# A change to a kernel

A Trainium2 kernel in Tile for eight cores. Each change is traced through the code before it is run; then its result is given, and at the end why.

## The inputs

From the reference program:

~~~python
kernel_name = 'mk_sandwich_d1_jaxref_r8_7fdab2'
~~~

The reference program's inputs, by name, type and shape, before any split over the cores:

~~~text
L0_attn_x: bfloat16 [16, 256, 128]
L0_attn_W_attn: bfloat16 [384, 128]
L0_attn_W_proj: bfloat16 [128, 128]
L0_attn_lora_attn_A: bfloat16 [128, 64]
L0_attn_lora_attn_B: bfloat16 [64, 384]
L0_attn_lora_proj_A: bfloat16 [128, 64]
L0_attn_lora_proj_B: bfloat16 [64, 128]
L0_attn_bn_gamma: bfloat16 [384]
L0_attn_bn_beta: bfloat16 [384]
L0_ffn_gate_w: bfloat16 [16, 128]
L0_ffn_Wg: bfloat16 [16, 512, 128]
L0_ffn_Wu: bfloat16 [16, 512, 128]
L0_ffn_Wd: bfloat16 [16, 128, 512]
L0_ffn_Sg: bfloat16 [256, 128]
L0_ffn_Su: bfloat16 [256, 128]
L0_ffn_Sd: bfloat16 [128, 256]
~~~

## The kernel

This version passes the check below.

~~~python
import numpy as np
import ml_dtypes
import concourse.bass as bass
from concourse import mybir
from concourse.libnrt import PhysicalAddress, get_dma_mask_from_physical, logical_to_physical_core_id
BF = mybir.dt.bfloat16
F32 = mybir.dt.float32
I32 = mybir.dt.int32
U32 = mybir.dt.uint32
F16 = mybir.dt.float16
A = mybir.AluOpType
ACT = mybir.ActivationFunctionType
X = mybir.AxisListType.X
G = [list(range(8))]
ALL = ("core_a", "core_b", "hbm")
EPS = 1e-5
NP = 4
BASE = 0x2F800000
def input_shard_spec():
    return {
        "L0_attn_x": (ALL, None, None),
        "L0_ffn_Wg": (ALL, None, None),
        "L0_ffn_Wu": (ALL, None, None),
        "L0_ffn_Wd": (ALL, None, None),
    }
def _consts():
    bf = {}
    fp = {}
    hf = {}
    p = np.arange(128)
    e, k, c = p // 64, (p % 64) // 4, p % 4
    col = np.arange(32)
    bf["cmask"] = np.where(p[None, :] <= p[:, None], 0.0, -1e30)
    bf["ones"] = np.ones((128, 128))
    bf["tri"] = (p[:, None] < p[None, :]).astype(np.float32)
    bf["off"] = np.full((128, 2), -16.5)
    mD = ((e[:, None] == col[None] // 16) & (k[:, None] == col[None] % 16)).astype(np.float32)
    bf["mD"] = np.concatenate([mD, np.zeros((128, 2))], axis=1)
    bf["mA"] = -0.5 * bf["mD"]
    bf["diag"] = (p[:, None] % 4 == np.repeat(np.arange(4), 16)[None]).astype(np.float32)
    hf["ident"] = np.eye(128)
    for h in range(2):
        rep = np.zeros((128, 128))
        for q in range(128):
            rep[(2 * c[q] + h) * 2 + e[q], q] = 1
        hf["rep%d" % h] = rep
    for r in range(4):
        hf["rr%d" % r] = ((p[:, None] // 4 == p[None, :] % 32) & (p[None, :] // 32 == r)).astype(np.float32)
    j32 = np.arange(32)
    hf["iota16"] = np.tile(np.repeat(np.arange(16) * 32, 32)[None], (128, 1))
    hf["iota32"] = np.tile(np.repeat(np.arange(32) - 15.5, 4)[None], (128, 1))
    hf["tval"] = np.tile((32 * p[:, None] + j32[None] - 2048), (1, 16))
    hf["c512"] = np.full((128, 16), 512.0)
    hf["ones"] = np.ones((128, 128))
    w = [float(2 ** (24 - 4 * i)) for i in range(NP)]
    fp["thr0"] = (BASE + (k * w[0]).astype(np.int64)).astype(np.int32).view(np.float32)[:, None]
    for i in range(NP):
        own = (e[:, None] == col[None] // 16) & (col[None] % 16 > 0)
        fp["wt%d" % i] = np.concatenate([np.where(own, w[i], 0.0), BASE + (k * w[1])[:, None] + np.zeros((128, 1)), (k * (w[min(i + 1, NP - 1)] - w[i]) * (i > 0))[:, None]], axis=1)
        for n in range(2):
            own = (col[None] // 16 == n) & (col[None] % 16 > 0) & (p[:, None] >= 0)
            fp["wl%d%d" % (n, i)] = np.concatenate([np.where(own, w[i], 0.0), np.full((128, 1), float(BASE))], axis=1)
    fp["one"] = np.ones((128, 32))
    return bf, fp, hf
def _pack(d, dt):
    offs, cols, o = {}, [], 0
    for k, v in d.items():
        offs[k] = (o, v.shape[1])
        cols.append(v)
        o += v.shape[1]
    return offs, np.concatenate(cols, axis=1).astype(dt)
def kernel(tc, ins, outs):
    nc = tc.nc
    V, S, P, T = nc.vector, nc.scalar, nc.gpsimd, nc.tensor
    ET = mybir.EngineType
    bfd, fpd, hfd = _consts()
    boff, barr = _pack(bfd, ml_dtypes.bfloat16)
    foff, farr = _pack(fpd, np.float32)
    hoff, harr = _pack(hfd, np.float16)
    hcd = nc.inline_tensor(harr, name="chf")
    idd = nc.inline_tensor(np.eye(128).astype(ml_dtypes.bfloat16), name="cid")
    bcd = nc.inline_tensor(barr, name="cbf")
    fcd = nc.inline_tensor(farr, name="cfp")
    x = ins["L0_attn_x"]
    out = outs[0]
    with tc.sbuf_pool(name="s", bufs=1) as sp, tc.psum_pool(name="ps", bufs=1) as pp, tc.tile_pool(
        name="dr", bufs=1, space=bass.MemoryType.DRAM
    ) as dp, tc.manual_schedule(engines={ET.PE, ET.Activation, ET.DVE, ET.Pool}):
        def sb(shape, dt, name):
            return sp.tile(shape, dt, name=name)
        def ps(name, shape, dt=F32):
            return pp.tile(shape, dt, name=name, tag="ps", bufs=8)
        def sync_dep(inst, on, reason):
            tc.add_manual_dep(inst, on.ins.name, mybir.DependencyInfo(mybir.DependencyClass.Sync, mybir.DependencyReason.DATA), reason=reason)
        la = sb([128, 2, 64], BF, "la")
        lb = sb([64, 512], BF, "lb")
        idt = sb([128, 128], BF, "idt")
        ident = idt[:]
        zt = sb([128, 1024], BF, "zt")
        V.memset(zt[:, 0:512].bitcast(I32), 0)
        P.dma_start(out=idt[:], in_=idd[:])
        S.preload_act_table_set("natural_log_exp_and_others")
        S.dma_start(out=lb[:, 0:384], in_=ins["L0_attn_lora_attn_B"][:])
        xt = sb([128, 4, 128], BF, "xt")
        for b in range(2):
            nc.sync.dma_start(out=xt[:, 2 * b : 2 * b + 2], in_=x[b].rearrange("(t p) d -> p t d", p=128))
        nc.sync.dma_start(out=la[:, 0, :], in_=ins["L0_attn_lora_attn_A"][:])
        w3 = sb([128, 384], BF, "w3")
        nc.sync.dma_start(out=w3[:], in_=ins["L0_attn_W_attn"].rearrange("(i b) c -> i (b c)", b=3))
        wp = sb([128, 128], BF, "wp")
        nc.sync.dma_start(out=wp[:], in_=ins["L0_attn_W_proj"][:])
        nc.sync.dma_start(out=la[:, 1, :], in_=ins["L0_attn_lora_proj_A"][:])
        nc.sync.dma_start(out=lb[:, 384:512], in_=ins["L0_attn_lora_proj_B"][:])
        gw = sb([16, 128], BF, "gw")
        nc.sync.dma_start(out=gw[:], in_=ins["L0_ffn_gate_w"][:])
        sgn = sb([128, 2, 2, 128], BF, "sgn")
        nc.sync.dma_start(out=sgn[:, 0], in_=ins["L0_ffn_Sg"].rearrange("(c i) d -> i c d", i=128))
        nc.sync.dma_start(out=sgn[:, 1], in_=ins["L0_ffn_Su"].rearrange("(c i) d -> i c d", i=128))
        sdn = sb([128, 256], BF, "sdn")
        nc.sync.dma_start(out=sdn[:], in_=ins["L0_ffn_Sd"][:])
        cb = sb(list(barr.shape), BF, "cb")
        nc.sync.dma_start(out=cb[:], in_=bcd[:])
        gb = sb([128, 2, 3], BF, "gb")
        late = []
        late.append(nc.sync.dma_start(out=gb[:, 0, :], in_=ins["L0_attn_bn_gamma"].rearrange("(b p) -> p b", p=128)))
        late.append(nc.sync.dma_start(out=gb[:, 1, :], in_=ins["L0_attn_bn_beta"].rearrange("(b p) -> p b", p=128)))
        late = []
        wgn = sb([128, 2, 2, 4, 128], BF, "wgn")
        late.append(nc.sync.dma_start(out=wgn[:, 0], in_=ins["L0_ffn_Wg"].rearrange("e (c i) d -> i e c d", i=128)))
        late.append(nc.sync.dma_start(out=wgn[:, 1], in_=ins["L0_ffn_Wu"].rearrange("e (c i) d -> i e c d", i=128)))
        wdn = sb([128, 2, 512], BF, "wdn")
        late.append(nc.sync.dma_start(out=wdn[:], in_=ins["L0_ffn_Wd"].rearrange("e d i -> d e i")))
        ch = sb(list(harr.shape), F16, "ch")
        late.append(nc.sync.dma_start(out=ch[:], in_=hcd[:]))
        cf = sb(list(farr.shape), F32, "cf")
        late.append(nc.sync.dma_start(out=cf[:], in_=fcd[:]))
        hD = dp.tile([4096, 128], BF, name="hD")
        eD = [dp.tile([4096, 128], BF, name="eD%d" % e) for e in range(2)]
        P.memset(zt[:, 512:1024].bitcast(I32), 0)
        ya = sb([128, 8, 4, 128], BF, "ya")
        P.memset(ya[:].rearrange("p r t d -> p (r t d)").bitcast(I32), 0)
        for z_ in eD:
            late.append(nc.sync.dma_start(out=z_[:].rearrange("(p t) d -> p (t d)", p=128).rearrange("p (u f) -> p u f", f=1024), in_=zt[:].unsqueeze(1).to_broadcast([128, 4, 1024])))
        def B(n):
            o, w = boff[n]
            return cb[:, o : o + w]
        def F(n):
            o, w = foff[n]
            return cf[:, o : o + w]
        def H(n):
            o, w = hoff[n]
            return ch[:, o : o + w]
        epsc = sb([128, 1], F32, "epsc")
        V.memset(epsc[:], EPS)
        def stats(src, n, name):
            st = sb([128, n, 6], F32, name + "st")
            mv = sb([128, n, 2], F32, name + "mv")
            for i in range(n):
                V.bn_stats(out=st[:, i, :], in_=src(i))
            for i in range(n):
                V.bn_aggr(out=mv[:, i, :], in_=st[:, i, :])
            return mv
        def rsqrt(var_ap, n, name, bias):
            ln = sb([128, n], F32, name + "ln")
            rs = sb([128, n], F32, name + "rs")
            S.activation(out=ln[:], in_=var_ap, func=ACT.Ln, bias=bias)
            S.activation(out=rs[:], in_=ln[:], func=ACT.Exp, scale=-0.5)
            return rs
        def warm(n):
            w_ = ps("warm", [128, 512])
            for _ in range(n):
                T.matmul(w_[:], lhsT=zt[:, 0:128], rhs=zt[:, 0:512], start=True, stop=True)
        warm(8)
        xn = sb([128, 4, 128], BF, "xn")
        xnT = sb([128, 512], BF, "xnT")
        laT = sb([64, 2, 128], BF, "laT")
        laT_p = ps("laT_p", [64, 128], BF)
        T.transpose(laT_p[:], la[:, 0, :], ident)
        mv1 = [None, None]
        rs1 = [None, None]
        for b in range(2):
            mv1[b] = stats(lambda i: xt[:, 2 * b + i, :], 2, "l1%d" % b)
            rs1[b] = rsqrt(mv1[b][:, :, 1], 2, "l1%d" % b, epsc[:])
            if b == 0:
                S.copy(out=laT[:, 0, :], in_=laT_p[:])
        xnT_p = [ps("xnT_p%d" % b, [128, 2, 128], BF) for b in range(2)]
        def ln1(b):
            for i in range(2):
                t = 2 * b + i
                V.tensor_scalar(out=xn[:, t, :], in0=xt[:, t, :], scalar1=mv1[b][:, i, 0:1], scalar2=rs1[b][:, i : i + 1], op0=A.subtract, op1=A.mult)
                T.transpose(xnT_p[b][:, i, :], xn[:, t, :], ident)
        wT_p = ps("wT_p", [128, 3, 128])
        wT = sb([128, 384], BF, "wT")
        def wm(b):
            T.matmul(wT_p[:, b, :], lhsT=w3[:, b * 128 : (b + 1) * 128], rhs=ident, start=True, stop=False)
            T.matmul(wT_p[:, b, :], lhsT=lb[:, b * 128 : (b + 1) * 128], rhs=laT[:, 0, :], start=False, stop=True)
        warm(1)
        ln1(0)
        S.copy(out=xnT[:, 0:256], in_=xnT_p[0][:].rearrange("p a b -> p (a b)"))
        wm(0)
        wm(1)
        wm(2)
        ln1(1)
        S.copy(out=wT[:].rearrange("c (i b) -> c b i", b=3), in_=wT_p[:])
        V.tensor_copy(out=xnT[:, 256:512], in_=xnT_p[1][:].rearrange("p a b -> p (a b)"))
        xa = [ps("xa%d" % b, [128, 512]) for b in range(3)]
        bst = sb([128, 18], F32, "bst")
        for b in range(3):
            T.matmul(xa[b][:], lhsT=wT[:, b * 128 : (b + 1) * 128], rhs=xnT[:], start=True, stop=True)
            V.bn_stats(out=bst[:, b * 6 : (b + 1) * 6], in_=xa[b][:])
        bsa = sb([128, 8, 18], F32, "bsa")
        with tc.collective(replica_groups=G, shared_outs=[bsa[:]], sems=1) as cc:
            inc = cc.remote_dma_broadcast_einops(bsa[:], bst[:], remote_sem=cc.sems[0], repeat="R p f -> S p R f")
            cc.wait_inc(cc.sems[0], inc, acquire=[bsa[:]])
        laT_q = ps("laT_q", [64, 128], BF)
        T.transpose(laT_q[:], la[:, 1, :], ident)
        S.copy(out=laT[:, 1, :], in_=laT_q[:])
        gwT_p = ps("gwT_p", [128, 16], BF)
        T.transpose(gwT_p[:], gw[:], ident[0:16, 0:16])
        wmT_p = ps("wmT_p", [128, 128])
        T.matmul(wmT_p[:], lhsT=wp[:], rhs=ident, start=True, stop=False)
        T.matmul(wmT_p[:], lhsT=lb[:, 384:512], rhs=laT[:, 1, :], start=False, stop=True)
        wmT = sb([128, 128], BF, "wmT")
        S.copy(out=wmT[:], in_=wmT_p[:])
        gwT = sb([128, 16], BF, "gwT")
        S.copy(out=gwT[:], in_=gwT_p[:])
        w2_p = ps("w2_p", [128, 128])
        T.matmul(w2_p[:], lhsT=wp[:], rhs=wmT[:], start=True, stop=True)
        w2T = sb([128, 128], BF, "w2T")
        S.copy(out=w2T[:], in_=w2_p[:])
        sT = sb([128, 2, 256], BF, "sT")
        t_ = ps("tsg", [128, 4, 128], BF)
        for m in range(2):
            for c in range(2):
                T.transpose(t_[:, 2 * m + c, :], sgn[:, m, c, :], ident)
        S.copy(out=sT[:].rearrange("p a b -> p (a b)"), in_=t_[:].rearrange("p a b -> p (a b)"))
        sdT = sb([128, 2, 128], BF, "sdT")
        t_ = ps("tsd", [128, 2, 128], BF)
        for c in range(2):
            T.transpose(t_[:, c, :], sdn[:, c * 128 : (c + 1) * 128], ident)
        S.copy(out=sdT[:], in_=t_[:])
        warm(9)
        bmv = sb([128, 3, 2], F32, "bmv")
        for b in range(3):
            got = V.bn_aggr(out=bmv[:, b, :], in_=bsa[:, :, b * 6 : (b + 1) * 6])
        for d_ in late:
            sync_dep(d_.ins, got, "after the statistics exchange")
        bln = sb([128, 3], F32, "bln")
        brs = sb([128, 3], F32, "brs")
        bsc = sb([128, 3], F32, "bsc")
        bbi = sb([128, 3], F32, "bbi")
        S.activation(out=bln[:], in_=bmv[:, :, 1], func=ACT.Ln, bias=epsc[:])
        S.activation(out=brs[:], in_=bln[:], func=ACT.Exp, scale=-0.5)
        bmg = sb([128, 3], F32, "bmg")
        V.scalar_tensor_tensor(out=bmg[:], in0=bmv[:, :, 0], scalar=-1.0, in1=gb[:, 0, :], op0=A.mult, op1=A.mult)
        V.tensor_tensor(out=bsc[:], in0=gb[:, 0, :], in1=brs[:], op=A.mult)
        for b in range(3):
            V.scalar_tensor_tensor(out=bbi[:, b : b + 1], in0=bmg[:, b : b + 1], scalar=brs[:, b : b + 1], in1=gb[:, 1, b : b + 1], op0=A.mult, op1=A.add)
        qkv = [sb([128, 512], BF, "qkv%d" % b) for b in range(3)]
        qT, kT, vT = qkv
        for b in range(2):
            hb = slice(b * 256, b * 256 + 256)
            S.activation(out=qT[:, hb], in_=xa[0][:, hb], func=ACT.Identity, scale=bsc[:, 0:1], bias=bbi[:, 0:1])
            V.tensor_scalar(out=kT[:, hb], in0=xa[1][:, hb], scalar1=bsc[:, 1:2], scalar2=bbi[:, 1:2], op0=A.mult, op1=A.add)
        S.activation(out=vT[:], in_=xa[2][:], func=ACT.Identity, scale=bsc[:, 2:3], bias=bbi[:, 2:3])
        scale = 128.0 ** -0.5
        mx = sb([128, 4], F32, "mx")
        nb = sb([128, 4], F32, "nb")
        l = sb([128, 4], F32, "l")
        pr = [sb([128, 384], BF, "pr%d" % b) for b in range(2)]
        sc = [ps("sc%d" % b, [128, 384]) for b in range(2)]
        for b in range(2):
            t0, t1 = slice(b * 256, b * 256 + 128), slice(b * 256 + 128, b * 256 + 256)
            T.matmul(sc[b][:, 0:128], lhsT=qT[:, t1], rhs=kT[:, t0], start=True, stop=True)
            for o, t in ((128, t1), (256, t0)):
                T.matmul(sc[b][:, o : o + 128], lhsT=qT[:, t], rhs=kT[:, t], start=True, stop=False)
                T.matmul(sc[b][:, o : o + 128], lhsT=ident, rhs=B("cmask"), start=False, stop=True)
        for b in range(2):
            V.reduce_max(out=mx[:, 2 * b + 1 : 2 * b + 2], in_=sc[b][:, 0:256], axis=X)
            V.reduce_max(out=mx[:, 2 * b : 2 * b + 1], in_=sc[b][:, 256:384], axis=X)
            V.tensor_scalar(out=nb[:, 2 * b : 2 * b + 2], in0=mx[:, 2 * b : 2 * b + 2], scalar1=-scale, scalar2=None, op0=A.mult)
        v2_p = ps("v2_p", [128, 4, 128])
        for i in range(4):
            T.matmul(v2_p[:, i, :], lhsT=vT[:, i * 128 : (i + 1) * 128], rhs=w2T[:], start=True, stop=True)
        v2 = sb([128, 4, 128], BF, "v2")
        V.tensor_copy(out=v2[:], in_=v2_p[:])
        el2 = sb([128, 4], F32, "el2")
        for b in range(2):
            S.activation(out=pr[b][:, 0:256], in_=sc[b][:, 0:256], func=ACT.Exp, scale=scale, bias=nb[:, 2 * b + 1 : 2 * b + 2], accum_out=l[:, 2 * b + 1 : 2 * b + 2])
            S.activation(out=pr[b][:, 256:384], in_=sc[b][:, 256:384], func=ACT.Exp, scale=scale, bias=nb[:, 2 * b : 2 * b + 1], accum_out=l[:, 2 * b : 2 * b + 1])
        x1 = sb([128, 4, 128], F32, "x1")
        xp = sb([128, 4, 128], F32, "xp")
        h = sb([128, 4, 128], BF, "h")
        hT = sb([128, 512], BF, "hT")
        z_p = [None, None]
        for b in range(2):
            pT_p = ps("pT_p%d" % b, [128, 3, 128], BF)
            for i in range(3):
                T.transpose(pT_p[:, i, :], pr[b][:, i * 128 : (i + 1) * 128], ident)
            pT = sb([128, 3, 128], BF, "pT%d" % b)
            (S.copy if b else V.tensor_copy)(out=pT[:], in_=pT_p[:])
            z_p[b] = ps("z_p%d" % b, [128, 2, 128])
            T.matmul(z_p[b][:, 0, :], lhsT=pT[:, 2, :], rhs=v2[:, 2 * b, :], start=True, stop=True)
            T.matmul(z_p[b][:, 1, :], lhsT=pT[:, 0, :], rhs=v2[:, 2 * b, :], start=True, stop=False)
            T.matmul(z_p[b][:, 1, :], lhsT=pT[:, 1, :], rhs=v2[:, 2 * b + 1, :], start=False, stop=True)
        V.scalar_tensor_tensor(out=el2[:], in0=l[:], scalar=EPS, in1=l[:], op0=A.mult, op1=A.mult)
        wT_all = sb([128, 2, 2, 512], BF, "wT_all")
        wdT = sb([128, 2, 4, 128], BF, "wdT")
        def prep_t(n):
            t_ = ps("tw%d" % n, [128, 4, 128], BF)
            for c in range(4):
                T.transpose(t_[:, c, :], wgn[:, n // 2, n % 2, c, :] if n < 4 else wdn[:, n - 4, c * 128 : (c + 1) * 128], ident)
            return t_
        def prep_c(n, t_):
            S.copy(out=wT_all[:, n // 2, n % 2, :] if n < 4 else wdT[:, n - 4].rearrange("p a b -> p (a b)"), in_=t_[:].rearrange("p a b -> p (a b)"))
        mv2, rs2, mv3, rs3 = [None] * 2, [None] * 2, [None] * 2, [None] * 2
        st = [[sb([128, 2, 6], F32, "st%d%d" % (k, b)) for b in range(2)] for k in range(2)]
        mv = [[sb([128, 2, 2], F32, "mv%d%d" % (k, b)) for b in range(2)] for k in range(2)]
        def bn(k, b):
            for i in range(2):
                V.bn_stats(out=st[k][b][:, i, :], in_=z_p[b][:, i, :] if k == 0 else xp[:, 2 * b + i, :])
        def ag(k, b):
            for i in range(2):
                V.bn_aggr(out=mv[k][b][:, i, :], in_=st[k][b][:, i, :])
            if k == 0:
                hb = slice(b * 2, b * 2 + 2)
                V.tensor_tensor(out=el2[:, hb], in0=el2[:, hb], in1=mv[0][b][:, :, 1], op=A.add)
                rs2[b] = rsqrt(el2[:, hb], 2, "l2%d" % b, 0.0)
            else:
                rs3[b] = rsqrt(mv[1][b][:, :, 1], 2, "l3%d" % b, epsc[:])
        def xpo(b):
            for i in range(2):
                V.scalar_tensor_tensor(out=xp[:, 2 * b + i, :], in0=z_p[b][:, i, :], scalar=rs2[b][:, i : i + 1], in1=xt[:, 2 * b + i, :], op0=A.mult, op1=A.add)
        lg = ps("lg", [128, 4, 16])
        def ho(b, eng):
            hT_p = ps("hT_p%d" % b, [128, 2, 128], BF)
            for i in range(2):
                t = 2 * b + i
                V.tensor_scalar(out=h[:, t, :], in0=xp[:, t, :], scalar1=mv[1][b][:, i, 0:1], scalar2=rs3[b][:, i : i + 1], op0=A.subtract, op1=A.mult)
                T.transpose(hT_p[:, i, :], h[:, t, :], ident)
            eng(out=hT[:, b * 256 : b * 256 + 256], in_=hT_p[:].rearrange("p a b -> p (a b)"))
            for i in range(2):
                t = 2 * b + i
                T.matmul(lg[:, t, :], lhsT=hT[:, t * 128 : (t + 1) * 128], rhs=gwT[:], start=True, stop=True)
        bn(0, 0)
        ag(0, 0)
        w0, w1 = prep_t(0), prep_t(1)
        prep_c(0, w0)
        prep_c(1, w1)
        bn(0, 1)
        xpo(0)
        ag(0, 1)
        bn(1, 0)
        ag(1, 0)
        xpo(1)
        ho(0, S.copy)
        w2, w3_ = prep_t(2), prep_t(3)
        bn(1, 1)
        ag(1, 1)
        prep_c(2, w2)
        prep_c(3, w3_)
        ho(1, V.tensor_copy)
        for b in range(2):
            m2r = sb([128, 2], F32, "m2r%d" % b)
            P.tensor_tensor(out=m2r[:], in0=mv[0][b][:, :, 0], in1=rs2[b][:], op=A.mult)
            for i in range(2):
                t = 2 * b + i
                P.tensor_scalar(out=x1[:, t, :], in0=xp[:, t, :], scalar1=m2r[:, i : i + 1], scalar2=0.0, op0=A.subtract, op1=A.add)
        xD = dp.tile([512, 128], F32, name="xD")
        x1q = sb([128, 4, 128], F32, "x1q")
        gm = sb([128, 4], F32, "gm")
        V.reduce_max(out=gm[:], in_=lg[:], axis=X)
        ge = sb([128, 4, 16], F32, "ge")
        V.tensor_tensor(out=ge[:], in0=lg[:], in1=gm[:].unsqueeze(2).to_broadcast([128, 4, 16]), op=A.subtract)
        S.activation(out=ge[:], in_=ge[:], func=ACT.Exp)
        gs = sb([128, 4], F32, "gs")
        V.reduce_sum(out=gs[:], in_=ge[:], axis=X)
        V.reciprocal(out=gs[:], in_=gs[:])
        g2 = sb([128, 4, 16], F16, "g2")
        V.scalar_tensor_tensor(out=g2[:], in0=ge[:], scalar=2.0**-20, in1=gs[:].unsqueeze(2).to_broadcast([128, 4, 16]), op0=A.max, op1=A.mult)
        scT_p = [ps("scT_p%d" % i, [16, 256], F16) for i in range(2)]
        for i in range(4):
            T.transpose(scT_p[i // 2][:, (i % 2) * 128 : (i % 2) * 128 + 128], g2[:, i, :], H("ident"))
        scT = sb([16, 512], F16, "scT")
        S.copy(out=scT[:, 0:256], in_=scT_p[0][:])
        V.tensor_copy(out=scT[:, 256:512], in_=scT_p[1][:])
        xr = sb([16, 512], F16, "xr")
        xrv = xr[:].rearrange_multi_partition("(r a) f -> r a f", r=8)
        with tc.collective(replica_groups=G, shared_outs=[xr[:]], sems=1) as cc:
            inc = cc.remote_dma_broadcast_einops(xrv, scT[:], remote_sem=cc.sems[0], rearrange="R (S a) f -> S R a f")
            cc.wait_inc(cc.sems[0], inc, acquire=[xr[:]])
        w4, w5 = prep_t(4), prep_t(5)
        prep_c(4, w4)
        prep_c(5, w5)
        sD = dp.tile([16, 512], F16, name="sD")
        nc.sync.dma_start(out=sD[:], in_=xr[:])
        sth = sb([128, 2, 32], F16, "sth")
        for a in range(2):
            nc.sync.dma_start(out=sth[:, a, :], in_=sD[:].rearrange("(r a) (p j) -> a r p j", a=2, j=32)[a])
        Xh = [ps("Xh%d" % i, [128, 512]) for i in range(2)]
        for i in (1, 0):
            T.matmul(Xh[i][:], lhsT=H("rep%d" % i)[0:16, :], rhs=xr[:], start=True, stop=True)
        xst = nc.sync.dma_start(out=xD[:].rearrange("(t p) d -> p t d", p=128), in_=x1[:])
        nc.sync.dma_start(out=x1q[:].rearrange("p (b j) d -> p b (j d)", b=2), in_=xD[:].rearrange("(b p j) d -> p b (j d)", b=2, j=2))
        cD = sb([128, 1], BF, "cD")
        cA = sb([128, 1], BF, "cA")
        jD = sb([128, 512], BF, "jD")
        jA = sb([128, 512], BF, "jA")
        jF = sb([128, 34], F32, "jF")
        need = 511.5 - 2048.0
        thr = F("thr0")
        lo = sb([128, 2], I32, "lo")
        bs_p = [ps("bs_p%d" % e, [128, 2]) for e in range(2)]
        cn = [None] * NP
        def both(i):
            for e in range(2):
                V.scalar_tensor_tensor(out=jF[:, 0:33], in0=cn[i][:, 0:33], scalar=need, in1=F("wl%d%d" % (e, i)), op0=A.is_ge, op1=A.mult, accum_out=lo[:, e : e + 1] if i == NP - 1 else F("wl%d%d" % (e, i + 1))[:, 32:33])
        for i in range(NP):
            with nc.allow_low_precision(reason="counts are small integers"):
                S.activation(out=jA[:], in_=Xh[1][:], func=ACT.Sign, scale=-1.0, bias=thr, accum_out=cA[:])
                V.tensor_scalar(out=jD[:], in0=Xh[0][:], scalar1=thr, scalar2=-256.0, op0=A.is_ge, op1=A.add, accum_out=cD[:])
            if 0 < i < NP - 1:
                V.tensor_copy(out=F("wt%d" % i)[:, 32:33], in_=thi[:])
            if i:
                both(i - 1)
            if i == NP - 1:
                with tc.collective(replica_groups=G, shared_outs=[hD[:]], sems=1) as cc:
                    inc = cc.remote_dma_broadcast_einops(hD[:], h[:], remote_sem=cc.sems[0], repeat="R p t d -> S (R t p) d")
                    cc.wait_inc(cc.sems[0], inc, acquire=[hD[:]])
            cn[i] = ps("cn%d" % i, [128, 34])
            T.matmul(cn[i][:], lhsT=cA[:].to_broadcast([128, 128]), rhs=B("mA"), start=True, stop=False)
            T.matmul(cn[i][:], lhsT=cD[:].to_broadcast([128, 128]), rhs=B("mD"), start=False, stop=True)
            if i < NP - 1:
                thi = sb([128, 1], I32, "thr%d" % i)
                thr = thi[:].bitcast(F32)
                V.scalar_tensor_tensor(out=jF[:], in0=cn[i][:], scalar=need, in1=F("wt%d" % i), op0=A.is_ge, op1=A.mult, accum_out=thi[:])
        both(NP - 1)
        lov = lo[:].bitcast(F32)
        sg_p = [[ps("sg_p%d" % c, [128, 512]), ps("su_p%d" % c, [128, 512])] for c in range(2)]
        def shared_in(c):
            for m in range(2):
                T.matmul(sg_p[c][m][:], lhsT=sT[:, m, c * 128 : (c + 1) * 128], rhs=hT[:], start=True, stop=True)
        rt = [sb([128, 2], BF, "rt%d" % e) for e in range(2)]
        mk = [sb([128, 2, 32], F32, "mk%d" % e) for e in range(2)]
        cs = [sb([128, 2, 32], F32, "cs%d" % e) for e in range(2)]
        sl = [sb([128, 32], F32, "sl%d" % e) for e in range(2)]
        hi = [sb([128, 32], F16, "hi%d" % e) for e in range(2)]
        lo5 = [sb([128, 32], F16, "lo5%d" % e) for e in range(2)]
        MAGIC = 1.5 * 2.0**28
        def marks(e):
            T.matmul(bs_p[e][:], lhsT=B("ones")[0:1, :], rhs=B("off")[0:1, :], start=True, stop=False)
            with nc.allow_low_precision(reason="counts are small integers"):
                V.tensor_scalar(out=mk[e][:, 0, :], in0=sth[:, e, :], scalar1=lov[:, e : e + 1], scalar2=0.0, op0=A.is_gt, op1=A.add, accum_out=rt[e][:, 0:1])
                V.scalar_tensor_tensor(out=mk[e][:, 1, :], in0=sth[:, e, :], scalar=lov[:, e : e + 1], in1=mk[e][:, 0, :], op0=A.is_ge, op1=A.subtract, accum_out=rt[e][:, 1:2])
            T.matmul(bs_p[e][:, 1:2], lhsT=B("ones"), rhs=rt[e][:, 0:1], start=False, stop=False)
            T.matmul(bs_p[e][:], lhsT=B("tri"), rhs=rt[e][:], start=False, stop=True)
        def scan(e, k):
            V.tensor_tensor_scan(out=cs[e][:, k, :], data0=F("one"), data1=mk[e][:, k, :], initial=bs_p[e][:, k : k + 1], op0=A.mult, op1=A.add)
        def s_mul(e):
            V.tensor_tensor(out=cs[e][:], in0=cs[e][:], in1=mk[e][:], op=A.mult)
        def s_add(e):
            V.tensor_tensor(out=sl[e][:], in0=cs[e][:, 0, :], in1=cs[e][:, 1, :], op=A.add)
        def s_hi(e):
            V.tensor_scalar(out=hi[e][:], in0=sl[e][:], scalar1=MAGIC, scalar2=MAGIC, op0=A.add, op1=A.subtract)
        def s_lo(e):
            V.tensor_tensor(out=lo5[e][:], in0=sl[e][:], in1=hi[e][:], op=A.subtract)
        oA = [sb([128, 16, 32], F16, "oA%d" % e) for e in range(2)]
        oB = [sb([128, 8, 32, 4], F16, "oB%d" % e) for e in range(2)]
        vv = [[sb([128, 16, 32], F16, "vv%d%d" % (e, v)) for v in range(2)] for e in range(2)]
        ws = sb([128, 2, 4], F32, "ws")
        idx = sb([128, 2, 4], U32, "idx")
        xg = sb([128, 2, 4, 128], BF, "xg")
        def h_a(e):
            V.tensor_tensor(out=oA[e][:], in0=H("iota16").rearrange("p (a b) -> p a b", b=32), in1=hi[e][:].unsqueeze(1).to_broadcast([128, 16, 32]), op=A.is_equal)
        def h_b(e):
            V.tensor_tensor(
                out=oB[e][:],
                in0=H("iota32").rearrange("p (n a) -> p n a", a=4).unsqueeze(1).to_broadcast([128, 8, 32, 4]),
                in1=lo5[e][:].rearrange("p (g a) -> p g a", a=4).unsqueeze(2).to_broadcast([128, 8, 32, 4]),
                op=A.is_equal,
            )
        def h_v(e, v):
            V.tensor_tensor(out=vv[e][v][:], in0=oA[e][:], in1=(sth[:, e, :].unsqueeze(1).to_broadcast([128, 16, 32]) if v else H("tval").rearrange("p (a b) -> p a b", b=32)), op=A.mult)
        cps = [[sb([128, 4, 16], F16, "cps%d%d" % (e, v)) for v in range(2)] for e in range(2)]
        def compact(e, v):
            cp = ps("cp%d%d" % (e, v), [128, 64])
            for g in range(8):
                T.matmul(cp[:], lhsT=oB[e][:, g].rearrange("p n a -> p (n a)"), rhs=vv[e][v][:, :, 4 * g : 4 * g + 4].rearrange("p h a -> p a h"), start=g == 0, stop=g == 7)
            V.tensor_tensor(out=cps[e][v][:].rearrange("p a h -> p (a h)"), in0=cp[:], in1=B("diag"), op=A.mult)
        def spread(e, v):
            cq = ps("cq%d%d" % (e, v), [128, 4, 4])
            if v == 0:
                T.matmul(cq[:].rearrange("p a i -> p (a i)"), lhsT=H("ones")[0:1, :], rhs=H("c512")[0:1, :], start=True, stop=False)
            for r in range(4):
                T.matmul(cq[:], lhsT=H("rr%d" % r), rhs=cps[e][v][:].rearrange("p a (i r) -> p a i r", r=4)[:, :, :, r], start=v == 1 and r == 0, stop=r == 3)
            with nc.allow_low_precision(reason="exact integers"):
                V.reduce_sum(out=(ws if v else idx)[:, e, :], in_=cq[:].rearrange("p a i -> p i a"), axis=X)
        def gather(e):
            for i in range(4):
                P.indirect_dma_start(out=xg[:, e, i, :], out_offset=None, in_=hD[:], in_offset=bass.IndirectOffsetOnAxis(ap=idx[:, e, i : i + 1], axis=0))
        marks(0)
        marks(1)
        shared_in(0)
        shared_in(1)
        gu_s = []
        for c in range(2):
            gg = sb([128, 512], BF, "sgg%d" % c)
            S.activation(out=gg[:], in_=sg_p[c][0][:], func=ACT.Gelu)
            uu = sb([128, 512], BF, "suu%d" % c)
            S.copy(out=uu[:], in_=sg_p[c][1][:])
            gu_s.append((gg, uu))
        warm(3)
        scan(0, 0)
        scan(0, 1)
        scan(1, 0)
        s_mul(0)
        scan(1, 1)
        s_add(0)
        s_hi(0)
        s_mul(1)
        s_lo(0)
        h_a(0)
        h_b(0)
        h_v(0, 0)
        s_add(1)
        s_hi(1)
        s_lo(1)
        compact(0, 0)
        h_a(1)
        spread(0, 0)
        gather(0)
        warm(2)
        h_b(1)
        h_v(1, 0)
        h_v(0, 1)
        compact(1, 0)
        warm(1)
        spread(1, 0)
        gather(1)
        h_v(1, 1)
        compact(0, 1)
        warm(1)
        spread(0, 1)
        shs = sb([128, 2, 512], BF, "shs")
        scat = [[], []]
        xgT = sb([128, 8, 128], BF, "xgT")
        xs = sb([128, 8, 128], BF, "xs")
        hh = [sb([128, 4, 128], BF, "hh%d" % k) for k in range(8)]
        def trans(k):
            xgT_p = ps("xgT_p%d" % k, [128, 128], BF)
            T.transpose(xgT_p[:], xg[:, k // 4, k % 4, :], ident)
            V.tensor_copy(out=xgT[:, k, :], in_=xgT_p[:])
        gus = []
        def gu(k):
            g_p = ps("g_p%d" % k, [128, 4, 128])
            u_p = ps("u_p%d" % k, [128, 4, 128])
            for m, d_ in ((0, g_p), (1, u_p)):
                for c in range(4):
                    T.matmul(d_[:, c, :], lhsT=wT_all[:, m, k // 4, c * 128 : (c + 1) * 128], rhs=xgT[:, k, :], start=True, stop=True)
                if m == 0 and k < 7:
                    trans(k + 1)
            gg = sp.tile([128, 4, 128], BF, name="gg%d" % k, tag="gg", bufs=3)
            S.activation(out=gg[:], in_=g_p[:], func=ACT.Gelu)
            gus.append((gg, u_p))
        def gu_x(k):
            V.tensor_tensor(out=hh[k][:], in0=gus[k][0][:], in1=gus[k][1][:], op=A.mult)
        def eo(k):
            d_ = ps("eo_p%d" % k, [128, 128])
            for c in range(4):
                T.matmul(d_[:], lhsT=hh[k][:, c, :], rhs=wdT[:, k // 4, c, :], start=c == 0, stop=c == 3)
            w = ws[:, k // 4, k % 4 : k % 4 + 1]
            S.activation(out=xs[:, k, :], in_=d_[:], func=ACT.Copy, scale=w)
        def scatter(k):
            e = k // 4
            s_ = P.indirect_dma_start(out=eD[e][:], out_offset=bass.IndirectOffsetOnAxis(ap=idx[:, e, k % 4 : k % 4 + 1], axis=0), in_=xs[:, k, :], in_offset=None)
            for o_ in scat[e]:
                tc.declare_no_dep(from_inst=s_.ins, to_inst=o_.ins, reason="the rows of one expert's slots are distinct tokens")
            scat[e].append(s_)
        rc = sb([128, 2, 8, 4, 128], BF, "rc")
        def after(n0, insts):
            for i_ in nc.cur_bb.bb.instructions[n0:]:
                if "RemoteDMA" in type(i_).__name__:
                    for s_ in insts:
                        sync_dep(i_, s_, "all rows are in place")
        for k in range(10):
            if k == 0:
                trans(0)
            if k < 8:
                gu(k)
            if 1 <= k <= 8:
                gu_x(k - 1)
            if k >= 2:
                eo(k - 2)
            if k == 0:
                compact(1, 1)
            if k == 1:
                spread(1, 1)
        for c in range(2):
            V.tensor_tensor(out=shs[:, c, :], in0=gu_s[c][0][:], in1=gu_s[c][1][:], op=A.mult)
        for k in range(6):
            scatter(k)
        with tc.collective(replica_groups=G, shared_outs=[rc[:], ya[:]], sems=12) as cc:
            incs = [[None] * 4 for _ in range(2)]
            def send(e, t):
                n0 = len(nc.cur_bb.bb.instructions)
                src = eD[e][:].rearrange("(S b p j) d -> b j S p d", b=2, p=128, j=2)[t // 2, t % 2]
                incs[e][t] = cc.remote_dma_broadcast_einops(rc[:, e, :, t, :], src, remote_sem=cc.sems[4 * e + t], rearrange="R S p d -> S p R d")
                after(n0, scat[e] + (scat[1][1:2] if (e, t) == (0, 3) else []))
            send(0, 0)
            send(0, 1)
            send(0, 2)
            scatter(6)
            scatter(7)
            send(0, 3)
            S.preload_act_table_set("natural_log_exp_and_others")
            fin = [ps("fin%d" % t, [128, 128]) for t in range(4)]
            for t in range(4):
                for c in range(2):
                    T.matmul(fin[t][:], lhsT=shs[:, c, :].rearrange("i (b p j) -> i b j p", b=2, j=2)[:, t // 2, t % 2, :], rhs=sdT[:, c, :], start=c == 0, stop=False)
            warm(8)
            for t in range(4):
                send(1, t)
            for e in range(2):
                for t in range(4):
                    cc.wait_inc(cc.sems[4 * e + t], incs[e][t], acquire=[rc[:, e, :, t, :]])
            for t in range(4):
                for r in range(8):
                    T.matmul(fin[t][:], lhsT=ident, rhs=rc[:, 0, r, t, :], start=False, stop=False)
            yo = sb([128, 4, 128], BF, "yo")
            yt = sb([128, 4, 128], F32, "yt")
            st4 = sb([128, 4, 6], F32, "st4")
            mv4 = sb([128, 4, 2], F32, "mv4")
            rs4 = [None] * 4
            def fin_in(t):
                for r in range(8):
                    T.matmul(fin[t][:], lhsT=ident, rhs=rc[:, 1, r, t, :], start=False, stop=r == 7)
                V.bn_stats(out=st4[:, t, :], in_=fin[t][:])
            def fin_mid(t):
                V.bn_aggr(out=mv4[:, t, :], in_=st4[:, t, :])
                rs4[t] = rsqrt(mv4[:, t, 1:2], 1, "l4%d" % t, epsc[:])
                if t < 3:
                    S.activation(out=yt[:, t, :], in_=fin[t][:], func=ACT.Identity, scale=-1.0, bias=mv4[:, t, 0:1])
                else:
                    V.tensor_scalar(out=yt[:, t, :], in0=fin[t][:], scalar1=mv4[:, t, 0:1], scalar2=-1.0, op0=A.subtract, op1=A.mult)
            def fin_out(t):
                V.scalar_tensor_tensor(out=yo[:, t, :], in0=yt[:, t, :], scalar=rs4[t][:, 0:1], in1=x1q[:, t, :], op0=A.mult, op1=A.subtract, reverse1=True)
            fin_in(0)
            fin_mid(0)
            for t in range(1, 4):
                fin_in(t)
                fin_mid(t)
                fin_out(t - 1)
            fin_out(3)
            ov = out.rearrange("b t d -> (b t) d").rearrange("(r b p j) d -> b p r (j d)", r=8, b=2, j=2)
            for arm in tc.SwitchCoreId([ET.Pool, ET.SP]):
                first = arm.logical - arm.logical % 8
                phys = [logical_to_physical_core_id(first + r, arm.node_id_4, trn_type="TRN2") for r in range(8)]
                dst = PhysicalAddress.from_phys(phys[0], node_id=arm.node_id_4)
                masks = [get_dma_mask_from_physical(p_, phys[0]) for p_ in phys]
                me = arm.logical % 8
                for t in range(4):
                    cc.remote_dma(ya[:, me, t, :], yo[:, t, :], remote_sem=cc.sems[8 + t], pid=dst.pnc, routing_id=dst.rid, dma_engine_mask=masks[me])
                if me == 0:
                    for t in range(4):
                        cc.wait_inc(cc.sems[8 + t], sum(bin(m_).count("1") for m_ in masks), acquire=[ya[:, :, t, :]])
                    for b in range(2):
                        nc.sync.dma_start(out=ov[b], in_=ya[:, :, 2 * b : 2 * b + 2, :].rearrange("p r j d -> p r (j d)"))
~~~

## The check

Each version is built for the chip and then run in the instruction-level simulator with its race detector on. The run must end, and the outputs must be finite and agree with the reference within bounds. A version can fail by a data race, a semaphore race, a deadlock, NaN or inf, wrong values, a read of memory that it has not written, or a refusal by the build. The simulator fills memory that was never written with NaN and refuses most reads of bytes that still belong to an earlier tile. Tile gives a tile its slot at its first write; tiles of one tag take their slots in the order in which the code first writes them, while other ready work may be reordered; a deadlock over slots is found when the kernel is built.

## Change 1, to the kernel above

~~~diff
--- before.py
+++ after.py
@@ -15,7 +15,8 @@
 ALL = ("core_a", "core_b", "hbm")
 EPS = 1e-5
 NP = 4
-BASE = 0x2F800000
+HALF = 2**11
+BASE = 0x2F800000 - HALF
 def input_shard_spec():
     return {
         "L0_attn_x": (ALL, None, None),
@@ -35,8 +36,8 @@
     bf["tri"] = (p[:, None] < p[None, :]).astype(np.float32)
     bf["off"] = np.full((128, 2), -16.5)
     mD = ((e[:, None] == col[None] // 16) & (k[:, None] == col[None] % 16)).astype(np.float32)
-    bf["mD"] = np.concatenate([mD, np.zeros((128, 2))], axis=1)
-    bf["mA"] = -0.5 * bf["mD"]
+    hf["mD"] = np.concatenate([mD, np.zeros((128, 2))], axis=1)
+    hf["mA"] = -0.5 * hf["mD"]
     bf["diag"] = (p[:, None] % 4 == np.repeat(np.arange(4), 16)[None]).astype(np.float32)
     hf["ident"] = np.eye(128)
     for h in range(2):
@@ -59,7 +60,7 @@
         fp["wt%d" % i] = np.concatenate([np.where(own, w[i], 0.0), BASE + (k * w[1])[:, None] + np.zeros((128, 1)), (k * (w[min(i + 1, NP - 1)] - w[i]) * (i > 0))[:, None]], axis=1)
         for n in range(2):
             own = (col[None] // 16 == n) & (col[None] % 16 > 0) & (p[:, None] >= 0)
-            fp["wl%d%d" % (n, i)] = np.concatenate([np.where(own, w[i], 0.0), np.full((128, 1), float(BASE))], axis=1)
+            fp["wl%d%d" % (n, i)] = np.concatenate([np.where(own, w[i], 0.0), np.full((128, 1), float(BASE)), np.full((128, 1), float(HALF) if i == NP - 1 else 0.0)], axis=1)
     fp["one"] = np.ones((128, 32))
     return bf, fp, hf
 def _pack(d, dt):
@@ -345,6 +346,7 @@
         bn(0, 0)
         ag(0, 0)
         w0, w1 = prep_t(0), prep_t(1)
+        warm(5)
         prep_c(0, w0)
         prep_c(1, w1)
         bn(0, 1)
@@ -368,6 +370,7 @@
                 P.tensor_scalar(out=x1[:, t, :], in0=xp[:, t, :], scalar1=m2r[:, i : i + 1], scalar2=0.0, op0=A.subtract, op1=A.add)
         xD = dp.tile([512, 128], F32, name="xD")
         x1q = sb([128, 4, 128], F32, "x1q")
+        warm(4)
         gm = sb([128, 4], F32, "gm")
         V.reduce_max(out=gm[:], in_=lg[:], axis=X)
         ge = sb([128, 4, 16], F32, "ge")
@@ -402,9 +405,10 @@
             T.matmul(Xh[i][:], lhsT=H("rep%d" % i)[0:16, :], rhs=xr[:], start=True, stop=True)
         xst = nc.sync.dma_start(out=xD[:].rearrange("(t p) d -> p t d", p=128), in_=x1[:])
         nc.sync.dma_start(out=x1q[:].rearrange("p (b j) d -> p b (j d)", b=2), in_=xD[:].rearrange("(b p j) d -> p b (j d)", b=2, j=2))
-        cD = sb([128, 1], BF, "cD")
-        cA = sb([128, 1], BF, "cA")
-        jD = sb([128, 512], BF, "jD")
+        cD = sb([128, 1], F16, "cD")
+        cA = sb([128, 1], F16, "cA")
+        jD = sb([128, 640], BF, "jD")
+        Xs = sb([128, 640], F16, "Xs")
         jA = sb([128, 512], BF, "jA")
         jF = sb([128, 34], F32, "jF")
         need = 511.5 - 2048.0
@@ -414,11 +418,17 @@
         cn = [None] * NP
         def both(i):
             for e in range(2):
-                V.scalar_tensor_tensor(out=jF[:, 0:33], in0=cn[i][:, 0:33], scalar=need, in1=F("wl%d%d" % (e, i)), op0=A.is_ge, op1=A.mult, accum_out=lo[:, e : e + 1] if i == NP - 1 else F("wl%d%d" % (e, i + 1))[:, 32:33])
+                V.scalar_tensor_tensor(out=jF[:], in0=cn[i][:], scalar=need, in1=F("wl%d%d" % (e, i)), op0=A.is_ge, op1=A.mult, accum_out=lo[:, e : e + 1] if i == NP - 1 else F("wl%d%d" % (e, i + 1))[:, 32:33])
         for i in range(NP):
             with nc.allow_low_precision(reason="counts are small integers"):
-                S.activation(out=jA[:], in_=Xh[1][:], func=ACT.Sign, scale=-1.0, bias=thr, accum_out=cA[:])
-                V.tensor_scalar(out=jD[:], in0=Xh[0][:], scalar1=thr, scalar2=-256.0, op0=A.is_ge, op1=A.add, accum_out=cD[:])
+                if i == 0:
+                    S.activation(out=jA[:], in_=Xh[1][:], func=ACT.Sign, scale=-1.0, bias=thr, accum_out=cA[:])
+                    V.tensor_scalar(out=jD[:, 0:512], in0=Xh[0][:], scalar1=thr, scalar2=-256.0, op0=A.is_ge, op1=A.add, accum_out=cD[:])
+                    S.copy(out=Xs[:, 0:512], in_=Xh[0][:])
+                    S.copy(out=Xs[:, 512:640], in_=Xh[1][:, 0:128])
+                else:
+                    S.activation(out=jA[:, 0:384], in_=Xh[1][:, 128:512], func=ACT.Sign, scale=-1.0, bias=thr, accum_out=cA[:])
+                    V.tensor_scalar(out=jD[:], in0=Xs[:], scalar1=thr, scalar2=-320.0, op0=A.is_ge, op1=A.add, accum_out=cD[:])
             if 0 < i < NP - 1:
                 V.tensor_copy(out=F("wt%d" % i)[:, 32:33], in_=thi[:])
             if i:
@@ -428,8 +438,8 @@
                     inc = cc.remote_dma_broadcast_einops(hD[:], h[:], remote_sem=cc.sems[0], repeat="R p t d -> S (R t p) d")
                     cc.wait_inc(cc.sems[0], inc, acquire=[hD[:]])
             cn[i] = ps("cn%d" % i, [128, 34])
-            T.matmul(cn[i][:], lhsT=cA[:].to_broadcast([128, 128]), rhs=B("mA"), start=True, stop=False)
-            T.matmul(cn[i][:], lhsT=cD[:].to_broadcast([128, 128]), rhs=B("mD"), start=False, stop=True)
+            T.matmul(cn[i][:], lhsT=cA[:].to_broadcast([128, 128]), rhs=H("mA"), start=True, stop=False)
+            T.matmul(cn[i][:], lhsT=cD[:].to_broadcast([128, 128]), rhs=H("mD"), start=False, stop=True)
             if i < NP - 1:
                 thi = sb([128, 1], I32, "thr%d" % i)
                 thr = thi[:].bitcast(F32)
@@ -599,12 +609,12 @@
             V.tensor_tensor(out=shs[:, c, :], in0=gu_s[c][0][:], in1=gu_s[c][1][:], op=A.mult)
         for k in range(6):
             scatter(k)
-        with tc.collective(replica_groups=G, shared_outs=[rc[:], ya[:]], sems=12) as cc:
+        with tc.collective(replica_groups=G, shared_outs=[rc[:], ya[:]], sems=7) as cc:
             incs = [[None] * 4 for _ in range(2)]
             def send(e, t):
                 n0 = len(nc.cur_bb.bb.instructions)
                 src = eD[e][:].rearrange("(S b p j) d -> b j S p d", b=2, p=128, j=2)[t // 2, t % 2]
-                incs[e][t] = cc.remote_dma_broadcast_einops(rc[:, e, :, t, :], src, remote_sem=cc.sems[4 * e + t], rearrange="R S p d -> S p R d")
+                incs[e][t] = cc.remote_dma_broadcast_einops(rc[:, e, :, t, :], src, remote_sem=cc.sems[e * (1 + t)], rearrange="R S p d -> S p R d")
                 after(n0, scat[e] + (scat[1][1:2] if (e, t) == (0, 3) else []))
             send(0, 0)
             send(0, 1)
@@ -620,9 +630,9 @@
             warm(8)
             for t in range(4):
                 send(1, t)
-            for e in range(2):
-                for t in range(4):
-                    cc.wait_inc(cc.sems[4 * e + t], incs[e][t], acquire=[rc[:, e, :, t, :]])
+            cc.wait_inc(cc.sems[0], sum(incs[0]), acquire=[rc[:, 0]])
+            for t in range(4):
+                cc.wait_inc(cc.sems[1 + t], incs[1][t], acquire=[rc[:, 1, :, t, :]])
             for t in range(4):
                 for r in range(8):
                     T.matmul(fin[t][:], lhsT=ident, rhs=rc[:, 0, r, t, :], start=False, stop=False)
@@ -639,7 +649,7 @@
                 V.bn_aggr(out=mv4[:, t, :], in_=st4[:, t, :])
                 rs4[t] = rsqrt(mv4[:, t, 1:2], 1, "l4%d" % t, epsc[:])
                 if t < 3:
-                    S.activation(out=yt[:, t, :], in_=fin[t][:], func=ACT.Identity, scale=-1.0, bias=mv4[:, t, 0:1])
+                    P.tensor_scalar(out=yt[:, t, :], in0=fin[t][:], scalar1=mv4[:, t, 0:1], scalar2=-1.0, op0=A.subtract, op1=A.mult)
                 else:
                     V.tensor_scalar(out=yt[:, t, :], in0=fin[t][:], scalar1=mv4[:, t, 0:1], scalar2=-1.0, op0=A.subtract, op1=A.mult)
             def fin_out(t):
@@ -658,10 +668,10 @@
                 dst = PhysicalAddress.from_phys(phys[0], node_id=arm.node_id_4)
                 masks = [get_dma_mask_from_physical(p_, phys[0]) for p_ in phys]
                 me = arm.logical % 8
-                for t in range(4):
-                    cc.remote_dma(ya[:, me, t, :], yo[:, t, :], remote_sem=cc.sems[8 + t], pid=dst.pnc, routing_id=dst.rid, dma_engine_mask=masks[me])
+                for b in range(2):
+                    cc.remote_dma(ya[:, me, 2 * b : 2 * b + 2, :], yo[:, 2 * b : 2 * b + 2, :], remote_sem=cc.sems[5 + b], pid=dst.pnc, routing_id=dst.rid, dma_engine_mask=masks[me])
                 if me == 0:
-                    for t in range(4):
-                        cc.wait_inc(cc.sems[8 + t], sum(bin(m_).count("1") for m_ in masks), acquire=[ya[:, :, t, :]])
+                    for b in range(2):
+                        cc.wait_inc(cc.sems[5 + b], sum(bin(m_).count("1") for m_ in masks), acquire=[ya[:, :, 2 * b : 2 * b + 2, :]])
                     for b in range(2):
                         nc.sync.dma_start(out=ov[b], in_=ya[:, :, 2 * b : 2 * b + 2, :].rearrange("p r j d -> p r (j d)"))
~~~

### Trace

**Step 1. The diff in order.**
- `HALF = 2**11`, and `BASE` lowered by it. This feeds `thr0`, `wt*` and `wl*`.
- `mD` and `mA` move from `bf` to `hf`, so they leave tile `cb` for `ch`.
- Each `wl` constant grows from 33 to 34 columns.
- `warm(5)` comes after `prep_t(0), prep_t(1)`, and `warm(4)` before `gm`. Each takes one more tile of tag `ps` (8 slots).
- `cD` and `cA` become F16, `jD` becomes 640 wide, and `Xs` [128, 640] F16 is new.
- `both` uses all 34 columns.
- The loop has one form for trip 0 and another for trips 1 to 3.
- The count matmuls read `H("mA")` and `H("mD")`.
- The last collective goes from 12 semaphores to 7, with new indices in `send`, the waits and the return.
- In `fin_mid`, `S.activation` on `fin[t]` becomes `P.tensor_scalar` for t < 3.
- The return to core 0 is two transfers in place of four.

**Step 2. Threshold arithmetic.** Does the lowered base break exactness? `BASE` is now 0x2F7FF800. Values just below 2^30 have an fp32 ulp of 64, and 2048 is a multiple of it, so `float(BASE)` is exact. The steps `w` are 2^24, 2^20, 2^16 and 2^12. Every threshold is therefore BASE plus a multiple of 4096, and its low 12 bits are 0x800. An fp16 value in the normal range, widened to fp32, has 13 low zero bits, so `Sign` never sees a tie there. On the last trip column 33 of `cn` is 0, since the two trailing columns of `mD` and `mA` are zero. The test 0 >= -1536.5 is true, so HALF is added back and `lo` returns to the old grid. For i < 3 that column holds 0.0. Exact.

**Step 3. Counts per trip.** On trip 0, `cD` is count - 256 over 512 elements; if the immediate is added only once to the accumulator, that is what the passing form relies on. The A half gives -0.5 times the sign sum, which is count - 256. The offset per row pair is 512. On trips 1 to 3, 640 elements carry -320, and 384 signs carry an offset of 192, again 512 together. Four row pairs per expert give 2048, matching `need = 511.5 - 2048.0`. `Xs[:, 512:640]` holds `Xh[1][:, 0:128]`, and `Sign` covers 128:512, so no element is counted twice or missed. Integers up to 512 in size are exact in fp16. Both accumulations stay inside `allow_low_precision`.

**Step 4. New operands of the count.** `Xs` is written in both ranges on trip 0 by `S.copy`, before its first read on trip 1. The matmuls pair F16 `cA` and `cD` with F16 constants. `H("mA")` lies in `ch`, loaded by the same DMA that supplies `H("rep1")` and `H("ident")`, both read earlier. `jF` is 34 wide, as are `cn[i]` and `wl`, so the widened `both` has matching shapes. The write into `F("wl..")[:, 32:33]` leaves column 33 alone.

**Step 5. The two extra warm tiles.** Can a slot wait form a cycle? Around the first, the tiles first written are `sc0, sc1, v2_p, pT_p0, z_p0, pT_p1, z_p1, tw0, tw1, warm, hT_p0, lg`. At `warm(5)` the possible holders still needed are `z_p0`, `z_p1`, `tw0` and `tw1`: four of eight. The readers of `sc0`, `sc1`, `v2_p` and the `pT_p` tiles all stand earlier in the code. `warm` has no reader, so it frees itself once its matmuls end. At `warm(4)`, only `lg` among the older tiles awaits readers placed later; the remaining holders drain through earlier instructions. Neither tile closes a cycle.

**Step 6. Semaphores of the last collective.** `cc.sems[e * (1 + t)]` gives index 0 for all four sends with e = 0, and 1, 2, 3, 4 for e = 1. Could the shared index 0 release a reader early? The wait is `sum(incs[0])`, the full total of all four sends, and `acquire=[rc[:, 0]]` covers every t. Partial completions in any order cannot meet it before all have arrived. The return uses 5 and 6, so 7 semaphores cover indices 0 to 6.

**Step 7. The return transfer.** For b = 0 the source is `yo[:, 0:2]` and for b = 1 it is `yo[:, 2:4]`, with matching ranges of `ya`. Each core sends once per semaphore with `masks[me]`, and core 0 waits for the sum of the popcounts over eight masks. Acquired ranges `ya[:, :, 2 * b : 2 * b + 2, :]` match the following output DMAs. The counting is consistent.

**Step 8. The changed engine in `fin_mid`.** The new line is `P.tensor_scalar(out=yt[:, t, :], in0=fin[t][:], scalar1=mv4[:, t, 0:1], scalar2=-1.0, ...)`. The algebra (x - mean) * -1 equals the old Identity with scale -1 and bias mean, so the value is unchanged. Is the operand legal for the engine? `V, S, P, T = nc.vector, nc.scalar, nc.gpsimd, nc.tensor` makes `P` GpSimd. `fin = [ps("fin%d" % t, [128, 128]) for t in range(4)]`, and `ps` allocates from `tc.psum_pool`, so `in0` lies in PSUM. The Trainium skill's PSUM page states that GpSimd has no PSUM read or write port, and that any GpSimd operation with a PSUM operand fails the back end's verifier. The engine is named explicitly, so no engine choice by the builder can move the instruction.

Python emits this line three times, for t = 0, 1 and 2, with no runtime condition around it. The other `P.tensor_scalar`, writing `x1`, reads `xp`, which is an `sb` tile and thus legal; that one gives no cover to the new line.

**Step 9. Weighing.** Steps 2 to 7 leave the counting, shapes, slots and semaphores standing. Step 8 leaves an illegal operand, fixed in the program text and independent of data and schedule. It is met while the kernel is built, before any simulated run could show a race or a wrong value. The forecast is a refusal by the build over the GpSimd read of `fin[t]` in PSUM.

Verdict before the run: the build refuses it (chance of passing: 2 in 100).

### Result

The version was refused by the build.

~~~text
ValueError: I-1032 (InstTensorScalarPtr): ins[0], tensor 'fin0_952', is in PSUM, which the Pool engine (nc.gpsimd) cannot read or write, and the compiler refuses it. Issue this instruction on nc.vector or nc.scalar, or give it a tensor in SBUF
~~~

## Trying a fix

Step 8 of the trace already found this fault. `ins[0]`, tensor `fin0_952`, in instruction I-1032 is `fin[t]` for t = 0, read from PSUM by `P.tensor_scalar`; t = 1 and 2 repeat it. VectorE can read PSUM and keeps the work off ScalarE.

~~~diff
--- before.py
+++ after.py
@@ -649,8 +649,5 @@
                 V.bn_aggr(out=mv4[:, t, :], in_=st4[:, t, :])
                 rs4[t] = rsqrt(mv4[:, t, 1:2], 1, "l4%d" % t, epsc[:])
-                if t < 3:
-                    P.tensor_scalar(out=yt[:, t, :], in0=fin[t][:], scalar1=mv4[:, t, 0:1], scalar2=-1.0, op0=A.subtract, op1=A.mult)
-                else:
-                    V.tensor_scalar(out=yt[:, t, :], in0=fin[t][:], scalar1=mv4[:, t, 0:1], scalar2=-1.0, op0=A.subtract, op1=A.mult)
+                V.tensor_scalar(out=yt[:, t, :], in0=fin[t][:], scalar1=mv4[:, t, 0:1], scalar2=-1.0, op0=A.subtract, op1=A.mult)
             def fin_out(t):
                 V.scalar_tensor_tensor(out=yo[:, t, :], in0=yt[:, t, :], scalar=rs4[t][:, 0:1], in1=x1q[:, t, :], op0=A.mult, op1=A.subtract, reverse1=True)
~~~

All four slices now take the form that t = 3 already used, so no Pool instruction reads `fin`. The value stays (x - mean) * -1, and VectorE waits only for its own earlier `bn_aggr`, so no cycle arises. No tile or semaphore is added. What remains is a second fault hidden behind the refusal, in the shared index 0, the two-part return or the 640-element count; the recount of each holds. Chance of passing: 89 in 100.

The patched version was refused by the build.

~~~text
(TensorScalarPtr: I-523)Source Kernel "test_kernel:timed_kernel"File "kernel.py",line 446 [INTERNAL_ERROR] [NCC_IXCG995] DveReadAccumulator output must be a floating-point type, but it is Dtype::int32 - Please open a support ticket at https:/issues/new. You may also be able to obtain more information using the 'XLA_IR_DEBUG' and 'XLA_HLO_DEBUG' environment variables.
~~~

### A second try, on top of the first

The first fault is gone: no Pool operand in PSUM is named. Another refusal that it hid shows now. Counted from the hunk headers, line 446 is the `V.scalar_tensor_tensor` with `accum_out=thi[:]`, and `thi` is I32. That is the int32 output of the accumulator read which I-523 is refused for. The Trainium skill's page on DVE scalar operands says that this read fails a type check on int32. The change does not edit this line, and the passing version has it too, so what set the refusal off is not shown. The repair must supply a float output and keep the integer bits that `thr` views as F32. A bare view would store the sum's float bits, so an F32 tile followed by a converting copy is needed. `both(NP - 1)` writes the I32 `lo` the same way and is mended too.

~~~diff
--- before.py
+++ after.py
@@ -415,9 +415,10 @@
         thr = F("thr0")
         lo = sb([128, 2], I32, "lo")
+        lof = sb([128, 2], F32, "lof")
         bs_p = [ps("bs_p%d" % e, [128, 2]) for e in range(2)]
         cn = [None] * NP
         def both(i):
             for e in range(2):
-                V.scalar_tensor_tensor(out=jF[:], in0=cn[i][:], scalar=need, in1=F("wl%d%d" % (e, i)), op0=A.is_ge, op1=A.mult, accum_out=lo[:, e : e + 1] if i == NP - 1 else F("wl%d%d" % (e, i + 1))[:, 32:33])
+                V.scalar_tensor_tensor(out=jF[:], in0=cn[i][:], scalar=need, in1=F("wl%d%d" % (e, i)), op0=A.is_ge, op1=A.mult, accum_out=lof[:, e : e + 1] if i == NP - 1 else F("wl%d%d" % (e, i + 1))[:, 32:33])
         for i in range(NP):
             with nc.allow_low_precision(reason="counts are small integers"):
@@ -444,6 +445,9 @@
                 thi = sb([128, 1], I32, "thr%d" % i)
                 thr = thi[:].bitcast(F32)
-                V.scalar_tensor_tensor(out=jF[:], in0=cn[i][:], scalar=need, in1=F("wt%d" % i), op0=A.is_ge, op1=A.mult, accum_out=thi[:])
+                thf = sb([128, 1], F32, "thf%d" % i)
+                V.scalar_tensor_tensor(out=jF[:], in0=cn[i][:], scalar=need, in1=F("wt%d" % i), op0=A.is_ge, op1=A.mult, accum_out=thf[:])
+                V.tensor_copy(out=thi[:], in_=thf[:])
         both(NP - 1)
+        V.tensor_copy(out=lo[:], in_=lof[:])
         lov = lo[:].bitcast(F32)
         sg_p = [[ps("sg_p%d" % c, [128, 512]), ps("su_p%d" % c, [128, 512])] for c in range(2)]
~~~

Every accumulator output is now F32, F16 or BF. The sums are multiples of 2048 below 2^31, where fp32 steps by at most 128, so they are exact and the copies give the same int32 words. Each copy follows its producer on VectorE and precedes every reader of `thr` or `lov`, so no wait cycle arises. Four small F32 tiles are added. The remaining risk is another build refusal, since the passing version carried this line unharmed. Chance of passing: 80 in 100.

The patched version passed the check.

The run confirms that the two patches together pass (not run on a chip). The Pool read is cured. The F32 tiles and converting copies cure the second refusal for the check; no run tested `thi` and `lo` apart. "Another refusal that it hid" is unproven: the passing version has the same line, so the first patch may have brought it on. Given up is Pool's share of `fin_mid`, now on VectorE.

## Why change 1 failed

The rule that decides the first refusal is that Pool has no PSUM port, from the Trainium skill's PSUM page. Before the change the line for `t < 3` stood on ScalarE, which may read PSUM.

The second refusal has its own rule: the instruction that reads the DVE accumulator needs a floating-point output. An integer threshold therefore goes through an F32 tile and a converting copy. The sums are whole numbers that fp32 holds exactly, so the copied words are the same integers, and `thr` and `lov` may still view their bits as F32.

What protected the I32 outputs before the change is not shown. The passing version has them in the same two instructions.

On a chip. The build refuses this version, so no program exists and nothing reaches a chip.

The trace in hindsight. The forecast was right, and step 8 decided it and holds: it traced `P` to `nc.gpsimd` and `fin` to `tc.psum_pool`, and ruled out the builder choosing another engine.

Step 3 left one point as a condition, "if the immediate is added only once to the accumulator". The patched version keeps the new counts, the extra `warm` tiles and the 7 semaphores, and it passed. That settles those doubts in the simulator.

The trace weighed the values of the thresholds in step 2 but not the dtype of the accumulator outputs. The kernel's having passed with I32 there gave no reason to look. The first try's run showed that a line which has passed before can still be refused in a patched version, and its forecast had looked for a second fault in other places.

To carry over. When a change moves an instruction to `nc.gpsimd`, trace every operand back to the pool that allocated it: an operand in PSUM is refused by the build, even where the arithmetic is equivalent. Give each `accum_out` on VectorE a float tile, even where an integer one has passed before, and convert it with a copy where the kernel needs integers that the float holds exactly.
